# A change to a kernel

A Trainium2 kernel in raw Bass. Each change is traced through the code before it is run; then its result is given, and at the end why.

## The inputs

From the reference program:

~~~python
kernel_name = 'mk_adaln_ffn_d2_seqx_r4_b8ac17'
~~~

The reference program's inputs, by name, type and shape:

~~~text
x: float32 [32, 64, 512]
itok_B_1_198: int32 [32]
itok_B_0_7: int32 [32]
fside_8xS_0: float32 [8, 64]
L0_cond_weights: float32 [200, 64, 64]
L0_ffn_W_r: float32 [8, 512]
L0_ffn_b_r: float32 [8]
L0_ffn_W1: float32 [2048, 512]
L0_ffn_b1: float32 [2048]
L0_ffn_W2: float32 [512, 2048]
L0_ffn_b2: float32 [512]
L0_ffn_A1: float32 [8, 8, 512]
L0_ffn_B1: float32 [8, 2048, 8]
L0_ffn_A2: float32 [8, 8, 2048]
L0_ffn_B2: float32 [8, 512, 8]
L1_cond_weights: float32 [8, 64, 64]
L1_ffn_gate_w: float32 [512, 8]
L1_ffn_w_gate: float32 [8, 512, 352]
L1_ffn_w_up: float32 [8, 512, 352]
L1_ffn_w_down: float32 [8, 352, 512]
L1_ffn_sw_gate: float32 [512, 704]
L1_ffn_sw_up: float32 [512, 704]
L1_ffn_sw_down: float32 [704, 512]
~~~

## The kernel

This version passes the check below. Parts that the changes do not touch are left out, as marked.

~~~python
from contextlib import ExitStack
import concourse.bass as bass
from concourse import mybir
F32 = mybir.dt.float32
F32R = mybir.dt.float32r
BF16 = mybir.dt.bfloat16
I32 = mybir.dt.int32
ALU = mybir.AluOpType
ACT = mybir.ActivationFunctionType
AX = mybir.AxisListType
P = 128
D = 512
DC = D // P
SEQ = 64
E = 8
SUP = 512
# ... lines 17 to 23 stand in the diff
    FT = w1b.shape[0]
    ER = router0.shape[1] - E
    R = ER // E
    STEPS = NS * FT
    H1 = wdn1.shape[1]
    HC = -(-H1 // P)
    HP = sdn1.shape[0]
    SH = -(-HP // P)
# ... lines 32 to 46 stand in the diff
        def tensors(stack):
            return lambda name, shape, dt=F32: stack.enter_context(nc.sbuf_tensor(name, shape, dt))
        psum = lambda name, shape, dt=F32: top.enter_context(nc.psum_tensor(name, shape, dt))
        ps_h = psum("ps_h", [P, 2, SUP])
        ps_y = psum("ps_y", [P, TPS, D])
        ps_u = psum("ps_u", [P, 2, SUP])
        sb = tensors(top)
# ... lines 54 to 63 left out
        l0 = ExitStack()
        sb = tensors(l0)
        w2_hi = sb("w2_hi", [P, FT, D], F32R)
        w2_lo = sb("w2_lo", [P, FT, D], F32R)
        stage = ExitStack()
        w2_raw = tensors(stage)("w2_raw", [P, FT // 2, D])
        stage.close()
        z_base = sb("z_base", [P, N], F32R)
        z_step = sb("z_step", [P, N], F32R)
        m_base = sb("m_base", [P, N], BF16)
        m_step = sb("m_step", [P, N], BF16)
        xt_hi = [sb(f"xt_hi{u}", [P, DC, SUP], F32R) for u in range(2)]
        xt_lo = [sb(f"xt_lo{u}", [P, DC, SUP], F32R) for u in range(2)]
        w_raw = [sb(f"w_raw{u}", [P, WROW]) for u in range(2)]
        w_hl = [sb(f"w_hl{u}", [P, 2 * WT], F32R) for u in range(2)]
        b2s_hi = sb("b2s_hi", [P, D], F32R)
        b2s_lo = sb("b2s_lo", [P, D], F32R)
        b2_rows = sb("b2_rows", [P, D])
# ... lines 82 to 84 left out
        rt = {n: sb(f"rt_{n}", [P, J, E]) for n in ("l", "p", "q", "oh0", "oh1")}
        rc = {n: sb(f"rc_{n}", [P, J]) for n in ("m", "s")}
        w01 = sb("w01", [P, 2, J])
        wsum = sb("wsum", [P, J])
# ... lines 89 to 96 stand in the diff
        rw_raw = sb("rw_raw", [P, DC, E])
        rw_hl = sb("rw_hl", [P, DC, 2, E], F32R)
# ... lines 99 to 106 stand in the diff
        h0 = [sb(f"h0{u}", [P, SUP]) for u in range(2)]
        h1 = [sb(f"h1{u}", [P, SUP]) for u in range(2)]
        g_hi = [sb(f"g_hi{u}", [P, SUP], F32R) for u in range(2)]
# ... lines 110 to 112 left out
        wb = sb("wb", [P, 2, 2, SUP])
        xres = sb("xres", [P, TPS, D])
# ... lines 115 to 118 left out
        mainp.close()
        l0.close()
        l1 = ExitStack()
        sb = tensors(l1)
        acc = sb("acc", [P, J, D])
# ... lines 124 to 146 left out
        sb = tensors(shared)
# ... lines 148 to 161 left out
        shared.close()
        routed = ExitStack()
        sb = tensors(routed)
        eg_hi = sb("eg_hi", [P, 2, DC, 2 * H1], F32R)
        eg_lo = sb("eg_lo", [P, 2, DC, 2 * H1], F32R)
        xg = [sb(f"xg{u}", [P, D]) for u in range(2)]
        e_raw = sb("e_raw", [P, DC * 2 * H1 + HC * D])
        ed_hi = sb("ed_hi", [P, 2, HC, D], F32R)
        ed_lo = sb("ed_lo", [P, 2, HC, D], F32R)
# ... lines 171 to 179 left out
        yt = [sb(f"yt{u}", [P, D]) for u in range(2)]
        routed.close()
        l1.close()
# ... lines 183 to 189 stand in the diff
        u1_read = sem("u1_read")
        w01t_done = sem("w01t_done")
# ... lines 192 to 203 stand in the diff
        xt_st = [sem(f"xt_st{u}") for u in range(2)]
        lg_done = sem("lg_done")
        lu_done = sem("lu_done")
# ... lines 207 to 214 stand in the diff
        w2_in = [sem(f"w2_in{u}") for u in range(FT // 2)]
        w2_hi_done = sem("w2_hi_done")
        w2_lo_done = sem("w2_lo_done")
        w1_in = [sem(f"w1_in{u}") for u in range(2)]
        w1_hi_done = sem("w1_hi_done")
        w1_lo_done = sem("w1_lo_done")
        xt_in = [sem(f"xt_in{u}") for u in range(2)]
        wb_in = [sem(f"wb_in{u}") for u in range(2)]
        xres_in = sem("xres_in")
        x1_st = sem("x1_st")
        a_done = sem("a_done")
        z_done = sem("z_done")
        h0_done = sem("h0_done")
        h1_done = sem("h1_done")
        gch = sem("gch")
# ... lines 230 to 244 stand in the diff
        acc_in = [sem(f"acc_in{s}") for s in range(NS)]
        bdq_zero = sem("bdq_zero")
        bdq_done = sem("bdq_done")
# ... lines 248 to 306 left out
        def opened(eng, *sems, by=1):
            for which in sems:
                eng.sem_inc(which, by)
# ... lines 310 to 320 left out
        def mt_bank(n):
            return ps_y[:, n % 4, 0:SUP // 2].bitcast(BF16)
        def shared_halves(n):
# ... lines 324 to 327 left out
            return tuple(t[:, q:q + 2, :].rearrange("p q n -> p (q n)") for t in (sd_hi, sd_lo)) + (raw[:, 0:2 * D],)
        def load_matrix(eng, dst, k, width, which, j, h):
            table = (cond0, cond1)[k]
            off = h * SEQ if width == P else 0
            b = eng.value_load(it_row[k][0:1, bass.ds(j * 2 + h, 1)], min_val=0, max_val=table.shape[0] // SEQ - 1)
            eng.dma_start(dst[h * SEQ:(h + 1) * SEQ, bass.ds(j, 1), off:off + SEQ]
                          .rearrange("p a n -> p (a n)"), table[bass.ds(b * SEQ, SEQ), :]).then_inc(which, 16)
            if k == 1:
                eng.dma_start(side_col[h * SEQ:(h + 1) * SEQ, bass.ds(j, 1)],
# ... lines 337 to 346 stand in the diff
                             (b2s_raw[:], b2s),
# ... lines 348 to 422 stand in the diff
                             x1_d[n * SUP:(n + 1) * SUP, :].rearrange("(j p) n -> p j n", p=P)).then_inc(acc_in[n], 16)
                if n == 0:
                    sp.dma_start(gate_raw[:], gate1.rearrange("(c p) n -> p c n", p=P)).then_inc(gate_in, 16)
            for n in range(2, NS):
                sp.dma_start(acc[:, n * TPS:(n + 1) * TPS, :],
                             x1_d[n * SUP:(n + 1) * SUP, :].rearrange("(j p) n -> p j n", p=P)).then_inc(acc_in[n], 16)
            zero32 = zero16[:].bitcast(F32)
            for dst in (xc_d, out):
                for h in range(2):
                    sp.dma_start(dst[N:N + P, h * (D // 2):(h + 1) * (D // 2)], zero32).then_inc(zero_st, 16)
# ... lines 433 to 440 left out
            def load_expert(e):
# ... lines 442 to 445 left out
                sp.dma_start(e_raw[:, 0:gu].rearrange("p (c n) -> p c n", c=DC),
                             wgu1[e].rearrange("(c p) n -> p c n", p=P)).then_inc(e_in, 16)
                sp.dma_start(e_raw[:, gu:gu + full // P * D].rearrange("p (c n) -> p c n", n=D),
                             wdn1[e, 0:full, :].rearrange("(c p) n -> p c n", p=P)).then_inc(e_in, 16)
                sp.dma_start(e_raw[0:H1 - full, gu + full // P * D:], wdn1[e, full:H1, :]).then_inc(e_in, 16)
# ... lines 451 to 466 left out
        def _(pool):
            pool.sem_inc(w1_lo_done, 2)
            nc.gpsimd.memset(ident[:], 0.0).then_inc(const_set, 1)
            nc.gpsimd.memset(ident16[:], 0.0).then_inc(const_set, 1)
            nc.gpsimd.iota(rev8[:], pattern=[[-1, E]], base=E, channel_multiplier=0,
# ... lines 472 to 474 left out
            nc.gpsimd.iota(tok_id[:], pattern=[[P, J]], base=0, channel_multiplier=1).then_inc(const_set, 1)
            pool.wait_ge(const_set, 6)
            nc.gpsimd.affine_select(out=tri[:], in_=ones16[:], compare_op=ALU.is_gt, fill=0.0,
                                    base=0, pattern=[[1, P]], channel_multiplier=-1).then_inc(const_set, 1)
            nc.gpsimd.affine_select(out=ident[:], in_=ident[:], compare_op=ALU.not_equal, fill=1.0,
# ... lines 480 to 505 stand in the diff
                u = n % 2
                if n < DC:
                    for k in range(2):
                        pool.dma_start(s_raw[u][:, k * SH * P:k * SH * P + HP],
                                       sgu1[n * P:(n + 1) * P, k * HP:(k + 1) * HP]).then_inc(s_in[u], 16)
                else:
                    q = 2 * (n - DC)
                    rows = min(HP - (q + 1) * P, P)
                    pool.dma_start(s_raw[u][:, 0:D], sdn1[q * P:(q + 1) * P, :]).then_inc(s_in[u], 16)
                    pool.dma_start(s_raw[u][0:rows, D:2 * D], sdn1[(q + 1) * P:(q + 1) * P + rows, :])\
# ... lines 516 to 518 left out
            nc.gpsimd.iota(slot_tab[:, :, 0], pattern=[[1, P]], base=N, channel_multiplier=0).then_inc(slot_set, 1)
            nc.gpsimd.memset(slot_tab[:, :, 1], 0).then_inc(slot_set, 1)
            nc.gpsimd.iota(etile[:], pattern=[[1, ETAB]], base=0, channel_multiplier=0,
                           allow_small_or_imprecise_dtypes=True).then_inc(slot_set, 1)
            for n in range(2, DC + SH // 2):
                if n - 2 < DC:
                    pool.wait_ge(sg_lo_done, n - 1)
                else:
                    pool.wait_ge(s_hi_done, n - 1)
                    hi, lo, raw = shared_halves(n - 2)
                    nc.gpsimd.tensor_tensor(lo, raw, hi.bitcast(F32), ALU.subtract).then_inc(sd_lo_done, 1)
# ... lines 530 to 534 left out
            for n in range(DC + SH // 2 - 2, DC + SH // 2):
                pool.wait_ge(s_hi_done, n + 1)
                hi, lo, raw = shared_halves(n)
                nc.gpsimd.tensor_tensor(lo, raw, hi.bitcast(F32), ALU.subtract).then_inc(sd_lo_done, 1)
# ... lines 539 to 558 left out
            def x_low(t):
                pool.wait_ge(xg_f_done, t + 1)
                nc.gpsimd.tensor_tensor(xg_lo[:].rearrange("p c n -> p (c n)"), xg_f[:],
                                        xg_hi[:].rearrange("p c n -> p (c n)").bitcast(F32), ALU.subtract)                    .then_inc(xg_lo_done, 1)
            def products(t):
# ... lines 564 to 566 left out
                nc.gpsimd.tensor_tensor(rg[:, 0:H1], rs[:], ru[:], ALU.mult).then_inc(rg_done, 1)
            def g_low(t):
                pool.wait_ge(rgt_f_done, t + 1)
                nc.gpsimd.tensor_tensor(rgt_lo[:].rearrange("p c n -> p (c n)"), rgt_f[:],
                                        rgt_hi[:].rearrange("p c n -> p (c n)").bitcast(F32), ALU.subtract)                    .then_inc(rgt_lo_done, 1)
# ... lines 572 to 590 left out
                if t + 2 < SLOT_TILES:
                    x_low(t + 2)
                scatter_add(t)
# ... lines 594 to 609 stand in the diff
                act.wait_ge(lg_done, s + 1)
                act.wait_ge(lgt_done, s)
# ... lines 612 to 619 stand in the diff
                    act.wait_ge(d_done, i)
# ... lines 621 to 637 stand in the diff
                        i = s * FT + m * 2 + u
                        b = bias1[u][:, 0:1]
                        act.wait_ge(a_done, i + 1)
                        act.wait_ge(g_done, i + 1)
                        nc.scalar.activation(h0[u][:], ps_h[:, u, :], ACT.Gelu_apprx_tanh, bias=b)\
                            .then_inc(h0_done, 1)
                        act.wait_ge(z_done, i + 3)
# ... lines 645 to 652 stand in the diff
                act.wait_ge(s_in[u], 32 * (n // 2 + 1))
                act.wait_ge(pad_done, 3 if n == DC + SH // 2 - 1 else 2)
                hi, lo, raw = shared_halves(n)
# ... lines 656 to 675 left out
            for s in range(NS):
                for q in range(SH):
# ... lines 678 to 681 left out
                    nc.scalar.activation(sh_s[:], ps_h[:, q % 2, :], ACT.Silu).then_inc(sil_done, 1)
# ... lines 683 to 686 left out
                    if (s, q) == (NS - 2, ROWS_STEPS - 2):
                        act.wait_ge(r1_max, 1)
                        nc.scalar.activation(q1["q"][:], q1["l"][:], ACT.Exp).then_inc(r1_exp, 1)
# ... lines 690 to 699 left out
            def silu(t, u, first=False):
# ... lines 701 to 703 left out
                nc.scalar.activation(rs[:], ps_h[:, u, 0:H1], ACT.Silu).then_inc(rs_done, 1)
            def up(t, u):
                act.wait_ge(rup_done, t + 1)
                nc.scalar.copy(ru[:], ps_y[:, u, 0:H1]).then_inc(ru_done, 1)
# ... lines 708 to 740 left out
        def _(dve):
            dve.sem_inc(xt_lo_done, 4)
            dve.sem_inc(lu_done, 1)
            dve.sem_inc(g_done, 2)
            opened(dve, y_read)
            nc.vector.memset(bd[:], 0.0).then_inc(bd_zero, 1)
# ... lines 747 to 750 left out
            for hi, lo, raw in small:
                nc.vector.tensor_copy(hi, raw).then_inc(split_small, 1)
            for n, (hi, lo, raw) in enumerate(small):
                dve.wait_ge(split_small, n + 1)
                nc.vector.tensor_tensor(lo, raw, hi.bitcast(F32), ALU.subtract).then_inc(split_small, 1)
            for s in range(NS):
                for c in range(DC):
                    dve.wait_ge(xt_hi_done, s * DC + c + 1)
# ... lines 759 to 765 stand in the diff
            def link(ins):
                count[0] += 1
                ins.then_inc(rch, 1)
                dve.wait_ge(rch, count[0])
# ... lines 770 to 772 left out
            def route(rt, rc, parts, bias, oh0, oh1, w_0, w_1, r_max, r_exp):
                l, p, q, m = rt["l"][:], rt["p"][:], rt["q"][:], rc["m"][:]
                link(tt(p, parts[:, :, 0, :], parts[:, :, 1, :], ALU.add))
                if bias is not None:
                    link(tt(p, p, bias.unsqueeze(1).to_broadcast([P, J, E]), ALU.add))
                link(nc.vector.tensor_reduce(m, p, AX.X, ALU.max))
                tt(l, p, over_e(m), ALU.subtract).then_inc(r_max, 1)
                dve.wait_ge(r_exp, 1)
                link(nc.vector.tensor_reduce(m, q, AX.X, ALU.add))
                link(nc.vector.reciprocal(rc["s"][:], m))
                link(tt(p, q, over_e(rc["s"][:]), ALU.mult))
                rev = rev8[:].unsqueeze(1).to_broadcast([P, J, E])
                for oh, w in ((oh0, w_0), (oh1, w_1)):
                    link(nc.vector.tensor_reduce(w, p, AX.X, ALU.max))
                    link(tt(q, p, over_e(w), ALU.is_equal))
                    link(tt(q, q, rev, ALU.mult))
                    link(nc.vector.tensor_reduce(m, q, AX.X, ALU.max))
                    link(tt(oh, q, over_e(m), ALU.is_equal))
                    if oh is oh0:
                        link(nc.vector.tensor_scalar(q, p, 1.0, None, ALU.add))
                        link(tt(q, q, oh, ALU.mult))
                        link(tt(p, p, q, ALU.subtract))
            dve.wait_ge(lu_done, 2)
            route(rt, rc, lg[:], rb_rows[:], rt["oh0"][:], rt["oh1"][:], w01[:, 0, :], w01[:, 1, :],
                  r_max, r_exp)
            tt(wsum[:], w01[:, 0, :], w01[:, 1, :], ALU.add).then_inc(w01_ok, 1)
            link(tt(rt["l"][:], rt["oh1"][:], rt["oh0"][:], ALU.subtract))
            for s in range(NS):
                for k, oh in ((0, rt["oh0"]), (1, rt["l"])):
                    for h in range(2):
                        js = slice(s * TPS, (s + 1) * TPS)
                        last = nc.vector.tensor_scalar(
                            mexp[k][:, js, h * ER:(h + 1) * ER].rearrange("p j (e r) -> p j e r", r=R),
                            oh[:, js, :].unsqueeze(3).to_broadcast([P, TPS, E, R]), LORA_SCALE, None, ALU.mult)
                    last.then_inc(mexp_ok, 1)
            for n in range(2 * NS):
                s, k = n // 2, n % 2
                z, cols = (z_base, z_step)[k], slice(s * SUP, (s + 1) * SUP)
# ... lines 811 to 820 stand in the diff
                    with dve.Fori(0, FT // 2) as m:
                        for u in range(2):
                            i = s * FT + m * 2 + u
                            n = i * G_OPS
                            dve.wait_ge(wb_in[v], (s2 + 1) * 32)
                            dve.wait_ge(h0_done, i + 1)
                            tt(h0[u][:], h0[u][:], wb[:, v, 0, :], ALU.mult).then_inc(gch, 1)
                            dve.wait_ge(h1_done, i + 3)
                            tt(h1[u][:], h1[u][:], wb[:, v, 1, :], ALU.mult).then_inc(gch, 1)
# ... lines 830 to 836 left out
                            tt(g1_lo[u][:], h1[u][:], g1_hi[u][:].bitcast(F32), ALU.subtract).then_inc(gch, 1)
                            dve.wait_ge(gch, n + 5)
                            tt(g_lo[u][:], h0[u][:], g_hi[u][:].bitcast(F32), ALU.subtract).then_inc(g_done, 1)
                    jj = s * TPS
                    dve.wait_ge(xres_in, (s + 1) * 16)
                    for j in range(TPS):
                        last = nc.vector.scalar_tensor_tensor(
                            out=xres[:, j, :], in0=b2_rows[:], scalar=wsum[:, bass.ds(jj + j, 1)],
                            in1=xres[:, j, :], op0=ALU.mult, op1=ALU.add)
                    last.then_inc(xb_done, 1)
                    dve.wait_ge(d_done, 2 + (s + 1) * FT)
                    cols = bass.ds(s * SUP, SUP)
                    tt(zz[:], ps_u[:, 0, :], m_base[:, cols], ALU.mult).then_inc(ech, 1)
                    tt(zq[:], ps_u[:, 1, :], m_step[:, cols], ALU.mult).then_inc(ech, 1)
# ... lines 851 to 856 left out
                    tt(z2_lo[:], zz[:], z2_hi[:].bitcast(F32), ALU.subtract).then_inc(z2_ok, 1)
                    dve.wait_ge(xb_done, s + 1)
                    dve.wait_ge(y_done, 1 + s + 1)
# ... lines 860 to 867 stand in the diff
            for u in range(2):
                nc.vector.memset(bdq[u][:], 0.0).then_inc(bdq_zero, 1)
            for h in range(2):
                dve.wait_ge(cw1_in[h], 16 * 2 * J)
            dve.wait_ge(bdq_zero, 2)
            def diagonals(s):
                u = s % 2
                for h in range(2):
                    rows = slice(h * SEQ, (h + 1) * SEQ)
                    nc.vector.tensor_copy(bdq[u][rows, :, h * SEQ:(h + 1) * SEQ],
                                          cw1[rows, s * TPS:(s + 1) * TPS, :]).then_inc(bdq_done, 1)
            def low_s(n):
                dve.wait_ge(s_hi_done, n + 1)
                hi, lo, raw = shared_halves(n)
                tt(lo, raw, hi.bitcast(F32), ALU.subtract).then_inc(sg_lo_done, 1)
            def rows_step(s, k):
# ... lines 884 to 894 left out
                elif k < 4:
                    for c in (2 * k - 4, 2 * k - 3):
                        dve.wait_ge(xs_hi_done, s * DC + c + 1)
                        tt(xs_lo[s % 2][:, c, :], ps_u[:, c % 2, :], xs_hi[s % 2][:, c, :].bitcast(F32),
                           ALU.subtract).then_inc(xs_lo_done, 1)
# ... lines 900 to 974 left out
            tt(gate_hl[:, :, 1, :], gate_raw[:], gate_hl[:, :, 0, :].bitcast(F32), ALU.subtract).then_inc(gate_done, 1)
# ... lines 976 to 981 left out
            for s in range(NS):
                for q in range(SH):
# ... lines 984 to 987 left out
                    tt(sh_g[:], sh_s[:], ps_y[:, q % 2, :], ALU.mult).then_inc(mul_done, 1)
# ... lines 989 to 993 left out
                    tt(sh_lo[:, q, :], sh_g[:], sh_hi[:, q, :].bitcast(F32), ALU.subtract).then_inc(slo_done, 1)
# ... lines 995 to 1000 left out
                for j in range(TPS):
                    dve.wait_ge(sy_done, s * TPS + j + 1)
                    a = acc[:, s * TPS + j, :]
                    tt(a, ps_y[:, 2 + j % 2, :], a, ALU.add).then_inc(sy_read, 1)
# ... lines 1005 to 1010 left out
                    if (s, j) == (NS - 1, 0):
                        dve.wait_ge(slot_in, 16)
                        for k in range(2):
                            src = slot_tab[:, :, k]
                            last = nc.vector.tensor_copy(slot_f[:, k, :], src.bitcast(F32) if k else src)
# ... lines 1016 to 1027 left out
                    split_expert(e, e % 2, k)
        @block.tensor
        def _(pe):
            mm = nc.tensor.matmul
# ... lines 1032 to 1060 stand in the diff
                for c in range(DC):
                    mm(ps_h[0:2 * E, 0, :], rw_hl[:, c].rearrange("p k e -> p (k e)"), xt_hi[u][:, c, :],
                       start=(c == 0), stop=False)
                    last = mm(ps_h[0:2 * E, 0, :], rw_hl[:, c].rearrange("p k e -> p (k e)"), xt_lo[u][:, c, :],
                              start=False, stop=(c == DC - 1))
                last.then_inc(lg_done, 1)
                for c in range(DC):
                    mm(ps_h[:, 1, :], u1_hi[:, c, :], xt_hi[u][:, c, :], start=(c == 0), stop=False)
                    mm(ps_h[:, 1, :], u1_hi[:, c, :], xt_lo[u][:, c, :], start=False, stop=False)
                    last = mm(ps_h[:, 1, :], u1_lo[:, c, :], xt_hi[u][:, c, :], start=False, stop=(c == DC - 1))
                last.then_inc(u1_done, 1)
            logit_rows(NS - 1)
            pe.wait_ge(w01_ok, 1)
            pe.wait_ge(u1_read, NS)
            nc.tensor.transpose(ps_h[0:2 * J, 1, 0:P], w01[:].rearrange("p k j -> p (k j)"), ident[:])\
                .then_inc(w01t_done, 1)
            for n in range(2 * NS):
# ... lines 1078 to 1081 left out
                for j in range(TPS):
                    last = nc.tensor.transpose(mt_bank(n)[:, j * P:(j + 1) * P], mexp[k][:, s * TPS + j, :], ident16[:])
                last.then_inc(mt_done, 1)
            def w_chunk(u, half, c):
                at = half * (WT + ER) + c * P
                return w_hl[u][:, at:at + P]
            def hidden(i, s, v, u):
                pe.wait_ge(w1_lo_done, i + 3)
                pe.wait_ge(h1_done, i + 1)
                chunk = lambda half, c: w_chunk(u, half, c)
                for c in range(DC):
# ... lines 1093 to 1105 stand in the diff
            def down(i, f, u, half):
                if half == 0:
                    pe.wait_ge(g_done, i + 3)
                kw = dict(start=False, stop=False, skip_group_check=True)
                sl = lambda t: t[:, bass.ds(f, 1), :].rearrange("p a n -> p (a n)")
                for j in range(half * 2, half * 2 + 2):
                    cols = slice(j * P, (j + 1) * P)
                    mm(ps_y[:, j, :], g_hi[u][:, cols], sl(w2_hi), **kw)
                    mm(ps_y[:, j, :], g_hi[u][:, cols], sl(w2_lo), **kw)
                    last = mm(ps_y[:, j, :], g_lo[u][:, cols], sl(w2_hi), **kw)
                if half == 0:
                    a2 = w_hl[1 - u][:, WT - ER:WT + ER]
                    for k, g in ((0, g_hi), (0, g_lo), (1, g1_hi), (1, g1_lo)):
                        mm(ps_u[:, k, :], a2, g[u][:], **kw)
                if half == 1:
                    last.then_inc(d_done, 1)
            def zero_sums(s):
                pe.wait_ge(y_read, 1 + s)
                for j in range(TPS):
                    mm(ps_y[:, j, :], zero16[:, 0:P], zero16[:], start=True, stop=False, skip_group_check=True)
                for k in range(2):
                    mm(ps_u[:, k, :], zero16[:, 0:P], zero16[:], start=True, stop=False, skip_group_check=True)
            def step(i, s, v, f, u):
                hidden(i, s, v, u)
# ... lines 1130 to 1136 stand in the diff
                zero_sums(s)
# ... lines 1138 to 1148 stand in the diff
                down(base + FT - 1, FT - 1, 1, 0)
                down(base + FT - 1, FT - 1, 1, 1)
                pe.wait_ge(z2_ok, s + 1)
                for j in range(TPS):
                    cols = slice(j * P, (j + 1) * P)
                    mm(ps_y[:, j, :], z2_hi[:, cols], b2s_hi[:], start=False, stop=False, skip_group_check=True)
# ... lines 1155 to 1170 stand in the diff
                if k < 2:
                    pe.wait_ge(acc_in[s], 16)
                    pe.wait_ge(bdq_done, 2 * (s + 1))
                    if k == 0 and s:
                        pe.wait_ge(lg1_read, s)
                    for j in (2 * k, 2 * k + 1):
                        if j >= 2:
                            pe.wait_ge(xc_done, s * TPS + j - 1)
                        mm(ps_u[:, j % 2, :], bdq[u][:, j, :], acc[:, s * TPS + j, :], start=True, stop=True)\
# ... lines 1180 to 1203 left out
            def gate_up_shared(s, q):
                u, i, cols = s % 2, s * SH + q, slice(q * P, (q + 1) * P)
# ... lines 1206 to 1215 left out
            def down_shared(s, j):
# ... lines 1217 to 1220 left out
                cols = slice(j * P, (j + 1) * P)
# ... lines 1222 to 1231 left out
            for s in range(NS):
                for q in range(SH):
# ... lines 1234 to 1236 left out
                    if (s, q) == (NS - 2, ROWS_STEPS - 1):
# ... lines 1238 to 1240 left out
                        mm(ps_u[:, 0, P:2 * P], ones16[:], mask_row, start=True, stop=True).then_inc(cnt_done, 1)
# ... lines 1242 to 1327 left out
def layouts(v):
# ... lines 1329 to 1339 left out
    return dict(
# ... lines 1341 to 1348 left out
        w2=c(g["L0_ffn_W2"].T),
        b2=c(g["L0_ffn_b2"].reshape(1, 512)),
        b2s=c(np.concatenate([b2t, b2t], 0)),
        cond1=c(g["L1_cond_weights"].reshape(8 * 64, 64)),
        gate1=c(g["L1_ffn_gate_w"]),
        wgu1=c(np.concatenate([g["L1_ffn_w_gate"], g["L1_ffn_w_up"]], 2)),
        wdn1=c(g["L1_ffn_w_down"]),
        sgu1=c(np.concatenate([g["L1_ffn_sw_gate"], g["L1_ffn_sw_up"]], 1)),
        sdn1=c(g["L1_ffn_sw_down"]),
# ... lines 1358 to 1370 left out
~~~

## The check

Each version is built for the chip and then run in the instruction-level simulator with its race detector on. The run must end, and the outputs must be finite and agree with the reference within bounds. A version can fail by a data race, a semaphore race, a deadlock, NaN or inf, wrong values, a read of memory that it has not written, or a refusal by the build. The simulator fills memory that was never written with NaN and refuses most reads of bytes that still belong to an earlier tile.

## Change 1, to the kernel above

~~~diff
--- before.py
+++ after.py
@@ -17,7 +17,7 @@
 TPS = SUP // P
 LORA_SCALE = 2.0
 def adaln_ffn(nc, x, itok0, itok1, side, cond0, router0, router0_b, w1b, w2, b2, b2s,
-              cond1, gate1, wgu1, wdn1, sgu1, sdn1, out, debug=None):
+              cond1, gate1, wgu1, wdn1, sgu1, sdn1, out):
     N = x.shape[0]
     J = N // P
     NS = N // SUP
@@ -32,15 +32,16 @@
     SLOT_TILES = 2 * J + E - 1
     ETAB = SLOT_TILES + 1
     assert STEPS == 4 * J
+    PREP = [*range(2, NS), 0, 1]
     WT = (DC + 1) * P + ER
     WROW = w1b.shape[2]
     scr = lambda name, shape, dt=F32: nc.dram_tensor(name, shape, dt, kind="Internal").ap()
-    xt_hi_d = scr("xt_hi_d", (NS, P, DC * SUP))
-    xt_lo_d = scr("xt_lo_d", (NS, P, DC * SUP))
+    xt_hi_d = scr("xt_hi_d", (NS - 2, P, DC * SUP))
+    xt_lo_d = scr("xt_lo_d", (NS - 2, P, DC * SUP))
     wrow_d = scr("wrow_d", (2 * J, P))
     xc_d = scr("xc_d", (N + P, D))
     slot_d = scr("slot_d", (ETAB * P, 2), I32)
-    x1_d = out if debug == "x1" else scr("x1_d", (N, D))
+    x1_d = scr("x1_d", (N, D))
     with ExitStack() as top:
         def sem(name):
             return top.enter_context(nc.semaphore(name))
@@ -89,8 +90,11 @@
         w01_t = sb("w01_t", [2 * J, P])
         prep = ExitStack()
         sb = tensors(prep)
-        bd = sb("bd", [P, J, P])
-        x_in = sb("x_in", [P, TPS, D])
+        matrices = ExitStack()
+        bd = tensors(matrices)("bd", [P, J, P])
+        matrices.close()
+        mexp = [sb(f"mexp{k}", [P, J, P], BF16) for k in range(2)]
+        x_in = [sb(f"x_in{u}", [P, TPS, D]) for u in range(2)]
         u1_raw = sb("u1_raw", [P, DC, P])
         u1_hi = sb("u1_hi", [P, DC, P], F32R)
         u1_lo = sb("u1_lo", [P, DC, P], F32R)
@@ -99,8 +103,7 @@
         b2s_raw = sb("b2s_raw", [P, D])
         lg_t = sb("lg_t", [2 * E, SUP])
         u1t = sb("u1t", [P, N])
-        zf = sb("zf", [P, SUP])
-        mexp = [sb(f"mexp{k}", [P, J, P], BF16) for k in range(2)]
+        zf = [sb(f"zf{u}", [P, SUP]) for u in range(2)]
         prep.close()
         mainp = ExitStack()
         sb = tensors(mainp)
@@ -183,7 +186,7 @@
         const_set = sem("const_set")
         small_in = sem("small_in")
         it_in = sem("it_in")
-        bd_in = [sem(f"bd_in{h}") for h in range(2)]
+        bd_in = [[sem(f"bd_in{s}{h}") for h in range(2)] for s in range(NS)]
         lgt_done = sem("lgt_done")
         lgt_cp = sem("lgt_cp")
         u1_done = sem("u1_done")
@@ -192,12 +195,12 @@
         mexp_ok = sem("mexp_ok")
         mt_done = sem("mt_done")
         mt_read = sem("mt_read")
+        z_hi = sem("z_hi")
         z_ok = sem("z_ok")
         warm = sem("warm")
         bd_zero = sem("bd_zero")
-        bd_done = sem("bd_done")
         split_small = sem("split_small")
-        x_in_s = sem("x_in_s")
+        x_in_s = [sem(f"x_in_s{u}") for u in range(2)]
         cond_done = sem("cond_done")
         xt_hi_done = sem("xt_hi_done")
         xt_lo_done = sem("xt_lo_done")
@@ -207,8 +210,6 @@
         rch = sem("rch")
         r_max = sem("r_max")
         r_exp = sem("r_exp")
-        zt_done = sem("zt_done")
-        zt_read = sem("zt_read")
         w01_ok = sem("w01_ok")
         wt_sb = sem("wt_sb")
         wrow_st = sem("wrow_st")
@@ -230,15 +231,11 @@
         g_done = sem("g_done")
         d_done = sem("d_done")
         z2_ok = sem("z2_ok")
-        z2_t = sem("z2_t")
-        z2_cp = sem("z2_cp")
         y_done = sem("y_done")
         y_read = sem("y_read")
-        zero_done = sem("zero_done")
         ech = sem("ech")
         xb_done = sem("xb_done")
         l0_over = sem("l0_over")
-        it1_done = sem("it1_done")
         cw1_in = [sem(f"cw1_in{h}") for h in range(2)]
         gate_in = sem("gate_in")
         gate_done = sem("gate_done")
@@ -337,10 +334,25 @@
                               side[bass.ds(b * SEQ, SEQ), :]).then_inc(which, 16)
         @block.sync
         def _(sp):
-            opened(sp, *xt_st, x1_st, by=16)
+            opened(sp, x1_st, by=16)
             for k, itok in enumerate((itok0, itok1)):
                 sp.dma_start(it_row[k][:], itok).then_inc(it_in, 16)
-            sp.dma_start(x_in[:], x[0:SUP, :].rearrange("(j p) n -> p j n", p=P)).then_inc(x_in_s, 16)
+            def load_x(n):
+                s = PREP[n]
+                sp.dma_start(x_in[n % 2][:], x[s * SUP:(s + 1) * SUP, :].rearrange("(j p) n -> p j n", p=P))\
+                    .then_inc(x_in_s[n % 2], 16)
+            def load_bd(n):
+                with sp.Fori(PREP[n] * TPS, (PREP[n] + 1) * TPS) as j:
+                    load_matrix(sp, bd, 0, P, bd_in[n][0], j, 0)
+            def load_w2(f):
+                if f >= FT // 2:
+                    sp.wait_ge(w2_lo_done, f - FT // 2 + 1)
+                sp.dma_start(w2_raw[:, f % (FT // 2), :], w2[f * P:(f + 1) * P, :])\
+                    .then_inc(w2_in[f % (FT // 2)], 16)
+            load_x(0)
+            sp.wait_ge(it_in, 32)
+            sp.wait_ge(bd_zero, 1)
+            load_bd(0)
             for dst, src in ((u1_raw[:, :, 0:ER], router0[:, E:E + ER].rearrange("(c p) n -> p c n", p=P)),
                              (u1_raw[:, :, ER:P], router0[:, E:E + ER].rearrange("(c p) n -> p c n", p=P)),
                              (rw_raw[:], router0[:, 0:E].rearrange("(c p) n -> p c n", p=P)),
@@ -348,75 +360,67 @@
                              (rb_rows[:], router0_b[0:1, :].partition_broadcast(P)),
                              (b2_rows[:], b2[0:1, :].partition_broadcast(P))):
                 sp.dma_start(dst, src).then_inc(small_in, 16)
-            sp.wait_ge(it_in, 32)
-            sp.wait_ge(bd_zero, 1)
-            with sp.Fori(0, J) as j:
-                load_matrix(sp, bd, 0, P, bd_in[0], j, 0)
-            def load_w2(f):
-                if f >= FT // 2:
-                    sp.wait_ge(w2_lo_done, f - FT // 2 + 1)
-                sp.dma_start(w2_raw[:, f % (FT // 2), :], w2[f * P:(f + 1) * P, :])\
-                    .then_inc(w2_in[f % (FT // 2)], 16)
+            load_x(1)
+            for n in range(1, NS):
+                load_bd(n)
             for f in range(FT // 2):
                 load_w2(f)
-            for s in range(NS):
-                if s:
-                    sp.wait_ge(cond_done, 1 + s * DC)
-                    sp.dma_start(x_in[:], x[s * SUP:(s + 1) * SUP, :].rearrange("(j p) n -> p j n", p=P))\
-                        .then_inc(x_in_s, 16)
-                sp.wait_ge(xt_lo_done, 4 + (s + 1) * DC)
-                for half, dst in ((xt_hi, xt_hi_d), (xt_lo, xt_lo_d)):
-                    sp.dma_start(dst[s], half[s % 2][:].rearrange("p c n -> p (c n)").bitcast(F32))\
-                        .then_inc(xt_st[s % 2], 16)
-                for f in range(FT // 2 + 2 * s, FT // 2 + 2 * s + 2):
+            for n in range(NS):
+                if n + 2 < NS:
+                    sp.wait_ge(cond_done, 1 + (n + 1) * DC)
+                    load_x(n + 2)
+                    sp.wait_ge(xt_lo_done, 4 + (n + 1) * DC)
+                    for half, dst in ((xt_hi, xt_hi_d), (xt_lo, xt_lo_d)):
+                        sp.dma_start(dst[PREP[n] - 2], half[n % 2][:].rearrange("p c n -> p (c n)").bitcast(F32))\
+                            .then_inc(xt_st[n % 2], 16)
+                for f in range(FT // 2 + 2 * n, FT // 2 + 2 * n + 2):
                     load_w2(f)
-            sp.wait_ge(wt_sb, 1)
-            sp.dma_start(wrow_d, w01_t[:]).then_inc(wrow_st, 16)
-            sp.wait_ge(wrow_st, 16)
-            def load_super(s, v):
-                sl = s % NS
-                sp.dma_start(xt_hi[v][:].rearrange("p c n -> p (c n)").bitcast(F32),
-                             xt_hi_d[bass.ds(sl, 1)].rearrange("a p n -> p (a n)")).then_inc(xt_in[v], 16)
-                sp.dma_start(xt_lo[v][:].rearrange("p c n -> p (c n)").bitcast(F32),
-                             xt_lo_d[bass.ds(sl, 1)].rearrange("a p n -> p (a n)")).then_inc(xt_in[v], 16)
-                for k in range(2):
-                    sp.dma_start(wb[:, v, k, :],
-                                 wrow_d[bass.ds(k * J + sl * TPS, TPS), :].rearrange("(o j) p -> o (j p)", o=1)
-                                 .partition_broadcast(P)).then_inc(wb_in[v], 16)
             def load_w1(i, f, u):
                 sp.wait_ge(w1_lo_done, i + 1)
                 sp.dma_start(w_raw[u][:],
                              w1b[bass.ds(f, 1)].rearrange("a p n -> p (a n)")).then_inc(w1_in[u], 16)
-            for u in range(2):
-                sp.wait_ge(xt_st[u], 16 + 2 * 16 * (NS // 2))
-            sp.wait_ge(w2_lo_done, FT)
-            sp.wait_ge(z_ok, 2 * NS)
             load_w1(0, 0, 0)
             load_w1(1, 1, 1)
-            load_super(0, 0)
-            with sp.Fori(0, NS // 2) as s2:
-                for v in range(2):
-                    s = s2 * 2 + v
+            sp.wait_ge(wt_sb, 1)
+            sp.dma_start(wrow_d, w01_t[:]).then_inc(wrow_st, 16)
+            sp.wait_ge(wrow_st, 16)
+            def load_weights(s):
+                for k in range(2):
+                    sp.dma_start(wb[:, s % 2, k, :],
+                                 wrow_d[k * J + s * TPS:k * J + (s + 1) * TPS, :].rearrange("(o j) p -> o (j p)", o=1)
+                                 .partition_broadcast(P)).then_inc(wb_in[s % 2], 16)
+            def load_super(s):
+                for half, src in ((xt_hi, xt_hi_d), (xt_lo, xt_lo_d)):
+                    sp.dma_start(half[s % 2][:].rearrange("p c n -> p (c n)").bitcast(F32), src[s - 2])\
+                        .then_inc(xt_in[s % 2], 16)
+            sp.wait_ge(u1_done, NS)
+            load_weights(0)
+            load_weights(1)
+            for u in range(2):
+                sp.wait_ge(xt_st[u], 32 * (NS // 2 - 1))
+            for s in range(NS):
+                for u in range(2):
+                    load_w1(s * FT + 2 + u, 2 + u, u)
+                if s:
+                    sp.wait_ge(g_done, 2 + s * FT)
+                    if s + 1 < NS:
+                        load_super(s + 1)
+                        load_weights(s + 1)
+                else:
+                    sp.wait_ge(z_ok, 2 * NS)
+                    sp.wait_ge(u1_read, NS)
+                if s == 0:
+                    sp.wait_ge(lgt_done, NS)
+                sp.wait_ge(x1_st, 16 + 16 * s)
+                sp.dma_start(xres[:], x[s * SUP:(s + 1) * SUP, :].rearrange("(j p) n -> p j n", p=P))\
+                    .then_inc(xres_in, 16)
+                with sp.Fori(1, FT // 2) as m:
                     for u in range(2):
-                        load_w1(s * FT + 2 + u, 2 + u, u)
-                    sp.wait_ge(g_done, 2 + s * FT)
-                    load_super(s + 1, 1 - v)
-                    sp.wait_ge(x1_st, 16 + 16 * s)
-                    sp.dma_start(xres[:], x[bass.ds(s * SUP, SUP), :].rearrange("(j p) n -> p j n", p=P))\
-                        .then_inc(xres_in, 16)
-                    with sp.Fori(1, FT // 2) as m:
-                        for u in range(2):
-                            load_w1(s * FT + m * 2 + 2 + u, (m * 2 + 2 + u) % FT, u)
-                    sp.wait_ge(y_read, 1 + s + 1)
-                    sp.dma_start(x1_d[bass.ds(s * SUP, SUP), :].rearrange("(j p) n -> p j n", p=P), xres[:])\
-                        .then_inc(x1_st, 16)
+                        load_w1(m * 2 + (s * FT + 2 + u), (m * 2 + 2 + u) % FT, u)
+                sp.wait_ge(y_read, 1 + s + 1)
+                sp.dma_start(x1_d[s * SUP:(s + 1) * SUP, :].rearrange("(j p) n -> p j n", p=P), xres[:])\
+                    .then_inc(x1_st, 16)
             sp.wait_ge(x1_st, 16 + 16 * NS)
-            for v in range(2):
-                sp.wait_ge(xt_in[v], 32 * (NS // 2 + (v == 0)))
-                sp.wait_ge(wb_in[v], 32 * (NS // 2 + (v == 0)))
-                sp.wait_ge(w1_in[v], 16 * (STEPS // 2 + 1))
-            if debug == "x1":
-                return
             through(sp, l0_over, 5)
             for n in range(2):
                 sp.dma_start(acc[:, n * TPS:(n + 1) * TPS, :],
@@ -480,26 +484,35 @@
                                     base=0, pattern=[[-1, P]], channel_multiplier=1).then_inc(const_set, 1)
             nc.gpsimd.affine_select(out=ident16[:], in_=ident16[:], compare_op=ALU.not_equal, fill=1.0,
                                     base=0, pattern=[[-1, P]], channel_multiplier=1).then_inc(const_set, 1)
+            pool.wait_ge(it_in, 32)
+            pool.wait_ge(bd_zero, 1)
+            for n in range(NS):
+                with pool.Fori(PREP[n] * TPS, (PREP[n] + 1) * TPS) as j:
+                    load_matrix(pool, bd, 0, P, bd_in[n][1], j, 1)
             for f in range(FT):
                 pool.wait_ge(w2_hi_done, f + 1)
                 nc.gpsimd.tensor_tensor(w2_lo[:, f, :], w2_raw[:, f % (FT // 2), :], w2_hi[:, f, :].bitcast(F32),
                                         ALU.subtract).then_inc(w2_lo_done, 1)
             def low_w1(i, u):
-                    pool.wait_ge(w1_hi_done, i + 1)
-                    nc.gpsimd.tensor_tensor(w_hl[u][:, WT:WT + ER], w_raw[u][:, WT - ER:WT],
-                                            w_hl[u][:, WT - ER:WT].bitcast(F32), ALU.subtract)
-                    nc.gpsimd.tensor_tensor(w_hl[u][:, WT + ER:2 * WT], w_raw[u][:, 0:WT - ER],
-                                            w_hl[u][:, 0:WT - ER].bitcast(F32), ALU.subtract).then_inc(w1_lo_done, 1)
-            pool.wait_ge(it_in, 32)
+                pool.wait_ge(w1_hi_done, i + 1)
+                nc.gpsimd.tensor_tensor(w_hl[u][:, WT:WT + ER], w_raw[u][:, WT - ER:WT],
+                                        w_hl[u][:, WT - ER:WT].bitcast(F32), ALU.subtract)
+                nc.gpsimd.tensor_tensor(w_hl[u][:, WT + ER:2 * WT], w_raw[u][:, 0:WT - ER],
+                                        w_hl[u][:, 0:WT - ER].bitcast(F32), ALU.subtract).then_inc(w1_lo_done, 1)
+            low_w1(0, 0)
+            low_w1(1, 1)
+            pool.wait_ge(w1_lo_done, 4)
+            for n in range(2 * NS):
+                z, cols = (z_base, z_step)[n % 2], slice(n // 2 * SUP, (n // 2 + 1) * SUP)
+                pool.wait_ge(z_hi, n + 1)
+                nc.gpsimd.tensor_tensor(z[ER:P, cols], zf[n % 2][ER:P, :], z[ER:P, cols].bitcast(F32), ALU.subtract)\
+                    .then_inc(z_ok, 1)
+            pool.wait_ge(z_ok, 2 * NS)
             with pool.Fori(0, J) as j:
                 for h in range(2):
                     for u in range(2):
-                        low_w1(j * (STEPS // J) + h * 2 + u, u)
+                        low_w1(j * (STEPS // J) + h * 2 + 2 + u, u)
                     load_matrix(pool, cw1, 1, SEQ, cw1_in[h], j, h)
-            for u in range(2):
-                low_w1(STEPS + u, u)
-            if debug == "x1":
-                return
             through(pool, l0_over, 5)
             pool.wait_ge(pad_done, 2)
             def load_s(n):
@@ -594,16 +607,12 @@
         @block.scalar
         def _(act):
             act.sem_inc(h1_done, 2)
-            act.wait_ge(it_in, 32)
-            act.wait_ge(bd_zero, 1)
-            with act.Fori(0, J) as j:
-                load_matrix(act, bd, 0, P, bd_in[1], j, 1)
             def high_w2(f):
                 act.wait_ge(w2_in[f % (FT // 2)], 16 * (f // (FT // 2) + 1))
                 nc.scalar.copy(w2_hi[:, f, :], w2_raw[:, f % (FT // 2), :]).then_inc(w2_hi_done, 1)
             for s in range(NS):
                 if s >= 2:
-                    act.wait_ge(xt_st[s % 2], 16 + 32)
+                    act.wait_ge(xt_st[s % 2], 32 * (s // 2))
                 for c in range(DC):
                     act.wait_ge(cond_done, 1 + s * DC + c + 1)
                     nc.scalar.copy(xt_hi[s % 2][:, c, :], ps_y[:, c, :]).then_inc(xt_hi_done, 1)
@@ -612,8 +621,6 @@
                 nc.scalar.copy(lg_t[:], ps_h[0:2 * E, 0, :]).then_inc(lgt_cp, 1)
                 for f in range(s * (FT // NS), (s + 1) * (FT // NS)):
                     high_w2(f)
-            act.wait_ge(r_max, 1)
-            nc.scalar.activation(rt["q"][:], rt["l"][:], ACT.Exp).then_inc(r_exp, 1)
             def high_w1(i, u, n):
                 act.wait_ge(w1_in[u], n)
                 if not isinstance(i, int):
@@ -621,17 +628,18 @@
                     act.wait_ge(h1_done, i + 1)
                 nc.scalar.copy(bias1[u][:], w_raw[u][:, WT:WT + 1])
                 nc.scalar.copy(w_hl[u][:, 0:WT], w_raw[u][:, 0:WT]).then_inc(w1_hi_done, 1)
+            high_w1(0, 0, 16)
+            high_w1(1, 1, 16)
+            act.wait_ge(r_max, 1)
+            nc.scalar.activation(rt["q"][:], rt["l"][:], ACT.Exp).then_inc(r_exp, 1)
             act.wait_ge(w01t_done, 1)
             nc.scalar.copy(w01_t[:], ps_h[0:2 * J, 1, 0:P]).then_inc(wt_sb, 1)
             for n in range(2 * NS):
                 s, k = n // 2, n % 2
                 act.wait_ge(mt_done, n + 1)
                 nc.scalar.copy((m_base, m_step)[k][:, s * SUP:(s + 1) * SUP], mt_bank(n)).then_inc(mt_read, 1)
-            act.wait_ge(z_ok, 2 * NS)
             nc.scalar.activation(h0[0][:], zero16[:], ACT.Gelu_apprx_tanh).then_inc(warm, 1)
             act.wait_ge(warm, 1)
-            high_w1(0, 0, 16)
-            high_w1(1, 1, 16)
             with act.Fori(0, NS) as s:
                 with act.Fori(0, FT // 2) as m:
                     for u in range(2):
@@ -645,8 +653,6 @@
                         nc.scalar.activation(h1[u][:], ps_h[:, u, :], ACT.Gelu_apprx_tanh, bias=b)\
                             .then_inc(h1_done, 1)
                         high_w1(i + 2, u, (s * (FT // 2) + m + 2) * 16)
-            if debug == "x1":
-                return
             through(act, l0_over, 5)
             def high_s(n):
                 u = n % 2
@@ -759,7 +765,7 @@
                     nc.vector.tensor_tensor(xt_lo[s % 2][:, c, :], ps_y[:, c, :], xt_hi[s % 2][:, c, :].bitcast(F32),
                                             ALU.subtract).then_inc(xt_lo_done, 1)
                 dve.wait_ge(u1_done, s + 1)
-                nc.vector.tensor_copy(u1t[:, s * SUP:(s + 1) * SUP], ps_h[:, 1, :]).then_inc(u1_read, 1)
+                nc.vector.tensor_copy(u1t[:, PREP[s] * SUP:(PREP[s] + 1) * SUP], ps_h[:, 1, :]).then_inc(u1_read, 1)
             dve.wait_ge(lgt_done, NS)
             nc.vector.tensor_copy(lg[:].rearrange("p j k e -> p (j k e)"), ps_u[:, 0, 0:J * 2 * E]).then_inc(lu_done, 1)
             count = [0]
@@ -811,10 +817,10 @@
                 dve.wait_ge(mt_read, n + 1)
                 if n == 0:
                     dve.wait_ge(w2_lo_done, FT)
-                link(tt(zf[:], u1t[:, cols], (m_base, m_step)[k][:, cols], ALU.mult))
-                link(nc.vector.tensor_copy(z[:, cols], zf[:]))
-                link(tt(z[ER:P, cols], zf[ER:P, :], z[ER:P, cols].bitcast(F32), ALU.subtract))
-                dve.sem_inc(z_ok, 1)
+                if n >= 2:
+                    dve.wait_ge(z_ok, n - 1)
+                link(tt(zf[n % 2][:], u1t[:, cols], (m_base, m_step)[k][:, cols], ALU.mult))
+                nc.vector.tensor_copy(z[:, cols], zf[n % 2][:]).then_inc(z_hi, 1)
             with dve.Fori(0, NS // 2) as s2:
                 for v in range(2):
                     s = s2 * 2 + v
@@ -860,8 +866,6 @@
                     for j in range(TPS):
                         last = tt(xres[:, j, :], ps_y[:, j, :], xres[:, j, :], ALU.add)
                     last.then_inc(y_read, 1)
-            if debug == "x1":
-                return
             through(dve, l0_over, 5)
             for u in range(2):
                 nc.vector.memset(s_raw[u][:], 0.0).then_inc(pad_done, 1)
@@ -1032,29 +1036,29 @@
             def logit_rows(s):
                 pe.wait_ge(lgt_cp, s + 1)
                 for j in range(TPS):
-                    at = (s * TPS + j) * 2 * E
+                    at = (PREP[s] * TPS + j) * 2 * E
                     last = nc.tensor.transpose(ps_u[:, 0, at:at + 2 * E], lg_t[:, j * P:(j + 1) * P],
                                                ident[0:2 * E, 0:2 * E])
                 last.then_inc(lgt_done, 1)
             pe.sem_inc(z_done, 2)
             pe.sem_inc(d_done, 2)
             opened(pe, cond_done, y_done, ry_done)
-            for h in range(2):
-                pe.wait_ge(bd_in[h], 16 * J)
             pe.wait_ge(bd_zero, 1)
-            pe.wait_ge(split_small, 6)
             for s in range(NS):
                 u = s % 2
-                pe.wait_ge(x_in_s, (s + 1) * 16)
+                for h in range(2):
+                    pe.wait_ge(bd_in[s][h], 16 * TPS)
+                pe.wait_ge(x_in_s[u], (s // 2 + 1) * 16)
                 for c in range(DC):
                     pe.wait_ge(xt_lo_done, s * DC + c + 1)
                     for j in range(TPS):
-                        last = mm(ps_y[:, c, j * P:(j + 1) * P], x_in[:, j, c * P:(c + 1) * P],
-                                  bd[:, s * TPS + j, :], start=True, stop=True)
+                        last = mm(ps_y[:, c, j * P:(j + 1) * P], x_in[u][:, j, c * P:(c + 1) * P],
+                                  bd[:, PREP[s] * TPS + j, :], start=True, stop=True)
                     last.then_inc(cond_done, 1)
                 if s:
                     logit_rows(s - 1)
                 pe.wait_ge(xt_lo_done, 4 + (s + 1) * DC)
+                pe.wait_ge(split_small, 6)
                 if s:
                     pe.wait_ge(lgt_cp, s)
                     pe.wait_ge(u1_read, s)
@@ -1093,13 +1097,16 @@
                     mm(ps_h[:, u, :], chunk(0, c), xt_hi[v][:, c, :], start=(c == 0), stop=False)
                     mm(ps_h[:, u, :], chunk(0, c), xt_lo[v][:, c, :], start=False, stop=False)
                     mm(ps_h[:, u, :], chunk(1, c), xt_hi[v][:, c, :], start=False, stop=False)
-                zb = z_base[:, bass.ds(s * SUP, SUP)]
+                if s == 0 and isinstance(i, int):
+                    pe.wait_ge(z_ok, 1)
+                zb = z_base[:, s * SUP:(s + 1) * SUP]
                 mm(ps_h[:, u, :], chunk(0, DC), zb, start=False, stop=False)
                 mm(ps_h[:, u, :], chunk(1, DC), zb, start=False, stop=True).then_inc(a_done, 1)
             def second(i, s, u):
                 pe.wait_ge(h0_done, i + 1)
                 chunk = lambda half, c: w_chunk(u, half, c)
-                zs = z_step[:, bass.ds(s * SUP, SUP)]
+                pe.wait_ge(z_ok, 2 * (s + 1))
+                zs = z_step[:, s * SUP:(s + 1) * SUP]
                 mm(ps_h[:, u, :], chunk(0, DC), zs, start=False, stop=False, skip_group_check=True)
                 mm(ps_h[:, u, :], chunk(1, DC), zs, start=False, stop=True, skip_group_check=True)\
                     .then_inc(z_done, 1)
@@ -1130,7 +1137,7 @@
                 down(i - 1, f - 1, 1 - u, 0)
                 second(i, s, u)
                 down(i - 1, f - 1, 1 - u, 1)
-            def super_tile(s, s2, v, nxt):
+            def super_tile(s, v):
                 base = s * FT
                 hidden(base + 1, s, v, 1)
                 second(base, s, 0)
@@ -1138,11 +1145,13 @@
                 down(base, 0, 0, 0)
                 second(base + 1, s, 1)
                 down(base, 0, 0, 1)
+                pe.wait_ge(z_ok, 2 * NS)
                 with pe.Fori(1, FT // 2) as m:
                     for u in range(2):
-                        step(base + m * 2 + u, s, v, m * 2 + u, u)
-                if nxt is not None:
-                    pe.wait_ge(xt_in[1 - v], nxt)
+                        step(m * 2 + (base + u), s, v, m * 2 + u, u)
+                if s + 1 < NS:
+                    if s + 1 >= 2:
+                        pe.wait_ge(xt_in[1 - v], 32 * ((s + 1) // 2))
                     hidden(base + FT, s + 1, 1 - v, 0)
                 else:
                     pe.wait_ge(w1_lo_done, base + FT + 3)
@@ -1155,16 +1164,9 @@
                     mm(ps_y[:, j, :], z2_hi[:, cols], b2s_lo[:], start=False, stop=False, skip_group_check=True)
                     last = mm(ps_y[:, j, :], z2_lo[:, cols], b2s_hi[:], start=False, stop=True, skip_group_check=True)
                 last.then_inc(y_done, 1)
-            pe.wait_ge(z_ok, 2 * NS)
-            pe.wait_ge(xt_in[0], 32)
             hidden(0, 0, 0, 0)
-            with pe.Fori(0, NS // 2 - 1) as s2:
-                super_tile(s2 * 2, s2, 0, s2 * 32 + 32)
-                super_tile(s2 * 2 + 1, s2, 1, s2 * 32 + 64)
-            super_tile(NS - 2, NS // 2 - 1, 0, 16 * NS)
-            super_tile(NS - 1, NS // 2 - 1, 1, None)
-            if debug == "x1":
-                return
+            for s in range(NS):
+                super_tile(s, s % 2)
             through(pe, l0_over, 5)
             def rows_step(s, k):
                 u = s % 2
~~~

### Trace

1. The diff, hunk by hunk.
- Signature: `debug` and its early returns go.
- `PREP = [*range(2, NS), 0, 1]`; `xt_hi_d`, `xt_lo_d` shrink to NS-2 rows.
- SBUF: `bd` moves into a stack `matrices` closed at once; `mexp` is allocated next; `x_in` and `zf` become pairs.
- Semaphores: `bd_in[s][h]`, `x_in_s[u]`, new `z_hi`; several names removed.
- SP: `xt_st` no longer opened; loads reordered; stores only for n+2<NS; two `load_w1` hoisted; `load_super` split from `load_weights`; main loop unrolled; trailing waits on `xt_in`, `wb_in`, `w1_in` dropped.
- Pool: takes the h=1 `bd` loads, two early `low_w1`, the low half of z.
- ACT: loses the `bd` loads; `xt_st` count changes; `high_w1(0)`, `high_w1(1)` hoisted; `z_ok` wait removed before the warm-up Gelu.
- DVE: `u1t` columns by PREP; `zf[n % 2]`, `z_hi`.
- PE: PREP indices, per-s `bd_in` waits, `z_ok` waits moved into `hidden`, `second`, `super_tile`; the `z_ok` and `xt_in[0]` waits before `hidden(0, 0, 0, 0)` removed.

2. Sizes. J = 4·NS and `STEPS == 4 * J` give FT = 16. SP loads w2 chunks 8+2n and 9+2n for n<NS, reaching 15 only with NS = 4. So J = 16, N = 2048, PREP = [2,3,0,1].

3. Do `bd` and `mexp` clash? `bd` is 16·128·4 = 8192 bytes; the two `mexp` are 4096 each and cover it. The last `bd` read is the conditioning matmul at s=3, signalled by `cond_done`. DVE writes `mexp` after `dve.wait_ge(lgt_done, NS)`, which follows those matmuls on PE, where matmuls complete in order. The offset of `prep` shifts by nothing else: `x_in[0]` sits at 8192, `x_in[1]` at 16384.

4. `bd_in` counts. Each `load_bd(n)` runs TPS = 4 trips, one DMA each for k=0: 64 = `16 * TPS`. PE reads `bd[:, PREP[s] * TPS + j]` after both halves of `bd_in[s]`. Both issuers wait `it_in` 32 and `bd_zero` 1. Indices agree.

5. `x_in`. `load_x(2)` waits `cond_done` 5, the end of the s=0 matmuls on `x_in[0]`; `load_x(3)` waits 9. PE waits 16, 16, 32, 32 on `x_in_s[u]`, and each second load is issued only after PE passed the first wait, so one DMA is in flight per semaphore.

6. Scratch stores. n=0 stores super-tile 2 to row 0, n=1 super-tile 3 to row 1; each `xt_st[u]` ends at 32. ACT waits `32 * (s // 2)` = 32 for s=2,3 before overwriting `xt_hi`; DVE follows through `xt_hi_done`. After the prep, slot 0 holds super-tile 0 and slot 1 holds 1, as `super_tile(0, 0)` and `(1, 1)` need. `load_super(2)` at s=1 waits `g_done` 18, after the last `hidden` on slot 0; PE waits `xt_in[0]` 32, then `xt_in[1]` 32 at s=2. `wb_in[v]` reaches 32 then 64, matching `(s2 + 1) * 32`.

7. `wb` loaded early: it lies in `mainp`, over `prep`. `h0`, `h1` take 0–8191, `g_hi` 8192–12287; lines 110–112 are left out. The names `g_lo`, `g1_hi`, `g1_lo`, if pairs like `g_hi`, put `wb` at 24576–32767. There lie `u1_raw`, `u1_hi`, `u1_lo` (24576–30719), the router tiles and most of `b2s_raw`. `sp.wait_ge(u1_done, NS)` and `wt_sb` order the load after all those readers. `xres` then covers `lg_t` and part of `u1t`, and waits `z_ok` 8, `u1_read` 4, `lgt_done` 4. The new waits fit this layout.

8. `h0`, `h1` over `mexp`. ACT's warm-up write to `h0[0]` lost its `z_ok` wait, but follows `act.wait_ge(mt_done, n + 1)` up to 8, so every transpose reading `mexp` has finished. `g_hi` and its siblings overlay `x_in`, last read in the prep matmuls, long ordered.

9. z chain. DVE writes `zf[n % 2]` after `z_ok` n-1, i.e. after Pool finished step n-2 on the same slot. Pool waits `z_hi` n+1; its operands are SBUF, partitions ER to 127 for all three. `hidden(0)` waits `z_ok` 1 for `z_base` columns 0–511; `second` waits 2(s+1); the Fori bodies come after `z_ok` 8. Pool reaches the z loop after w2 lows, which need ACT's prep only, and `low_w1(0)`, `low_w1(1)`, whose `high_w1` precede `r_max` on ACT. No cycle appears.

10. w1 counts. SP issues i = 0..65. Pool: 2 early plus 16·4 with offset 2, ending at 65. ACT: 2 plus i+2 up to 65. `load_w1(2)` waits `w1_lo_done` 3 (2 opened plus step 0). The dropped trailing waits are covered: ACT consumes the last `w1_in`, and the extra wrap-around `load_super` is gone. `w_raw` and `w_hl` are in `l0`; `w2_raw` (16 KiB) overlays only `z_base` and `z_step`, guarded by DVE's `w2_lo_done` wait at n=0.

11. Removed PE waits before `hidden(0, 0, 0, 0)`: what did `z_ok` 8 protect? `hidden(0)` writes `ps_h[:, 0]`, last read by the `lg_t` copy, ordered through `lgt_cp`. `hidden(1)` writes `ps_h[:, 1]`, which ACT reads in `nc.scalar.copy(w01_t[:], ps_h[0:2 * J, 1, 0:P])`. ACT makes that copy before the `mt_read` copies. `z_ok` 1 needs `z_hi` 1, which needs `mt_read` 1, an ACT increment on completion of a later instruction in a FIFO queue; also `isinstance(i, int)` makes PE wait `z_ok` 1 inside `hidden(0)`. That bank is ordered.

12. `zero_sums(0)` writes all four `ps_y` banks, which `mt_bank(n)` uses: n=0..7 on banks n % 4. ACT reads bank 3 last at n=7. PE's waits before `zero_sums(0)` include `y_read` 1 (opened), `z_ok` 2, and `h0_done` 1 in `second(0, 0, 0)`. Does `h0_done` close it? That Gelu comes on ACT after all eight `mt_read` copies and after `act.wait_ge(warm, 1)`, whose increment fires when the warm-up, queued behind the copies, completes. The Trainium skill, "PSUM — Partial Sum Buffer", states ScalarE's queue is strict FIFO and engine-attached increments fire on completion. The line order `second(base, s, 0)` before `zero_sums(s)` is printed. `ps_u[:, 0]` was read by DVE at `lu_done`, before `z_hi`. Closed.

13. `g_*`, `zz`, `zq` against `u1t` and `zf`, which live until `z_ok` 8. DVE writes those only after its z loop, but Pool may still read `zf[0]`, `zf[1]` (about 44.4–48.5 KiB) for n=6,7. `g_*` end at 24576. `zz`, `zq`, `z2_*` follow `xres` (from 40960) and are written after `xres_in` 16, whose DMA waits `z_ok` 8. Their declarations are left out, but that wait covers them anywhere.

14. Space: `prep` grows by 8192 + 2048 − 8192 = 2 KiB to about 48.5 KiB, near the estimated `mainp` size of 48 KiB; lines 54–63 are left out, so the total cannot be formed.

15. Weighing. No printed line gives a certain fault. The riskiest new access is `zero_sums(0)` on the `mt_bank` banks after the `z_ok` wait was dropped, closed by `pe.wait_ge(h0_done, i + 1)` behind `act.wait_ge(warm, 1)`. Remaining risk: an overlay race in unprinted tiles, then space. The version is expected to pass.

Verdict before the run: it passes the check (chance of passing: 62 in 100).

### Result

The version passed the check.

## Why change 1 passed

A near version failed with a data race:

~~~text
RaceCondition: Serialization hazard (Pool instruction with Q7 core 4 reading SBUF partitions 64-79 then Pool instruction with Q7 core 0 reading SBUF partitions 64-79): the earlier instruction is Pool instruction #50 and engine Pool is only synchronized with Pool instructions through #46 when the current instruction issues; two Q7 cores both reading, or both writing, the same 16 SBUF partitions at the same time can corrupt data and hang the Pool engine (seen on trn2 hardware). Make the Pool engine wait for the earlier instruction's completion before it issues the current one.
Earlier instruction:
[cut]
~~~

From that version to this one:

~~~diff
--- before.py
+++ after.py
@@ -502,4 +502,5 @@
             low_w1(0, 0)
             low_w1(1, 1)
+            pool.wait_ge(w1_lo_done, 4)
             for n in range(2 * NS):
                 z, cols = (z_base, z_step)[n % 2], slice(n // 2 * SUP, (n // 2 + 1) * SUP)
@@ -507,4 +508,5 @@
                 nc.gpsimd.tensor_tensor(z[ER:P, cols], zf[n % 2][ER:P, :], z[ER:P, cols].bitcast(F32), ALU.subtract)\
                     .then_inc(z_ok, 1)
+            pool.wait_ge(z_ok, 2 * NS)
             with pool.Fori(0, J) as j:
                 for h in range(2):
~~~

The fragile place is the new z loop on Pool. Its `tensor_tensor` works on `z[ER:P, cols]` and `zf[n % 2][ER:P, :]`, and ER = 64, since the same ER columns of `router0` fill both `u1_raw[:, :, 0:ER]` and `u1_raw[:, :, ER:P]`, and `mexp` holds two halves of ER in P = 128. On both sides of it stand `low_w1` instructions that start at partition 0. Q7 cores are counted from the operand's start partition, so partitions 64-79 belong to core 4 in `low_w1` and to core 0 in the z step. The rule comes from the message: two cores reading, or writing, the same 16 partitions at once can corrupt data and hang Pool. The Trainium skill, "GPSIMD Engine Reference", adds that consecutive Pool instructions are no barrier between cores.

The near version lacked both waits. Its message names core 4 first and core 0 second on partitions 64-79, that is, an instruction starting at partition 0, then the first z step. The w2 subtractions are already ordered, because `z_hi` 1 follows DVE's `dve.wait_ge(w2_lo_done, FT)`. That leaves the four instructions of the two early `low_w1` calls, which matches the gap from #46 to #50. `pool.wait_ge(w1_lo_done, 4)` (2 opened plus 2) holds Pool until `low_w1(1, 1)` completes. `pool.wait_ge(z_ok, 2 * NS)` guards the opposite turn before the `Fori`; no run with it alone removed is shown. The earlier kernel did this subtraction on DVE, so no such pair arose.

The trace in hindsight. The trace reached the pass while missing the risk that the near version shows. Step 9 noted operands on "partitions ER to 127" but never compared them with the neighbouring `low_w1` instructions, and neither new Pool wait is mentioned. Step 15 ranked `zero_sums(0)` riskiest instead. Steps 13 and 14 miscount the size of `prep`: the printed tiles, summed without padding, put `zf` at bytes 43392 to 47487 (about 42.4 to 46.4 KiB, not 44.4 to 48.5) and end `prep` at about 46.4 KiB, not 48.5. Their conclusions do not depend on these figures. Steps 7, 13 and 14 rested on left-out declarations and a guessed layout. The result settles both open doubts for the check: no overlay race in unprinted tiles, and the space fits. It settles nothing about the chip.

To carry over. When work on a partition slice that does not start at 0 moves onto Pool, compare its start partition with the Pool instructions before and after it, and look for a completion wait at each change of start partition.
